# Deepening the gather ring and its lead over the tile loop, and unrolling the last stretch of tiles

A Trainium2 kernel in raw Bass, reviewed for correctness before it was run.

## The reference

~~~python
import numpy as np
import jax
import jax.numpy as jnp
def _softmax(x, axis=-1):
    return jax.nn.softmax(x, axis=axis)
def _gelu(x):
    return jax.nn.gelu(x, approximate=True)
def _silu(x):
    return jax.nn.silu(x)
def _sigmoid(x):
    return jax.nn.sigmoid(x)
def _layernorm(x, axis=-1, eps=1e-05):
    m = jnp.mean(x, axis=axis, keepdims=True)
    v = jnp.var(x, axis=axis, keepdims=True)
    return (x - m) / jnp.sqrt(v + eps)
def _scatter_add(tgt, idx, src, axis=0):
    return tgt.at[idx].add(src)
def _segment_sum(src, seg, n):
    return jax.ops.segment_sum(src, seg, n)
kernel_name = 'mk_gnn_resnorm_d1_gnn_r8_579c97'
def setup_inputs(seed: int=0):
    np.random.seed(seed)
    _w = jnp.asarray
    def _rec_inputs():
        import jax
        import jax.numpy as jnp
        _gk = jax.random.key(seed)
        x = -0.0001006 + 1 * jax.random.normal(jax.random.fold_in(_gk, 1), (6250, 96), jnp.float32)
        _s = jax.random.randint(jax.random.fold_in(_gk, 2), (50000,), 0, 6250, jnp.int32)
        _d = jax.random.randint(jax.random.fold_in(_gk, 3), (50000,), 0, 6250, jnp.int32)
        _loop = jnp.arange(6250, dtype=jnp.int32)
        src = jnp.concatenate([_s, _d, _loop])
        dst = jnp.concatenate([_d, _s, _loop])
        _o = jnp.argsort(dst, stable=True)
        src = src[_o]
        dst = dst[_o]
        return (x, src, dst)
    x, src, dst = _rec_inputs()
    def _L0_gnn_setup():
        import jax, jax.numpy as jnp
        import numpy as np
        N_NODES = 6250
        N_EDGES = 100000
        D_MODEL = 96
        HEADS = 4
        key = jax.random.key(seed)
        ks = jax.random.split(key, 6)
        scale = 1.0 / np.sqrt(D_MODEL)
        return {'embeds': jax.random.normal(ks[0], (N_NODES, D_MODEL), dtype=jnp.float32), 'qW': jax.random.normal(ks[1], (D_MODEL, D_MODEL), dtype=jnp.float32) * scale, 'kW': jax.random.normal(ks[2], (D_MODEL, D_MODEL), dtype=jnp.float32) * scale, 'vW': jax.random.normal(ks[3], (D_MODEL, D_MODEL), dtype=jnp.float32) * scale, 'rows': jax.random.randint(ks[4], (N_EDGES,), 0, N_NODES, dtype=jnp.int32), 'cols': jax.random.randint(ks[5], (N_EDGES,), 0, N_NODES, dtype=jnp.int32)}
    _L0_gnn_all = _L0_gnn_setup()
    _L0_gnn_in = {k: v for k, v in _L0_gnn_all.items() if k in ('qW', 'kW', 'vW')}
    del _L0_gnn_all
    return {'x': x, 'src': src, 'dst': dst, 'L0_gnn_qW': _L0_gnn_in['qW'], 'L0_gnn_kW': _L0_gnn_in['kW'], 'L0_gnn_vW': _L0_gnn_in['vW']}
def reference(x, src, dst, L0_gnn_qW, L0_gnn_kW, L0_gnn_vW):
    import jax
    import jax.numpy as jnp
    def _L0_gnn_ref(embeds, qW, kW, vW, rows, cols):
        import jax, jax.numpy as jnp
        import numpy as np
        N_NODES = 6250
        N_EDGES = 100000
        D_MODEL = 96
        HEADS = 4
        nvar, d = embeds.shape
        dh = d // HEADS
        e = rows.shape[0]
        q = (embeds[rows] @ qW).reshape(e, HEADS, dh)
        k = (embeds[cols] @ kW).reshape(e, HEADS, dh)
        v = (embeds[cols] @ vW).reshape(e, HEADS, dh)
        scores = jnp.clip(jnp.einsum('ehd,ehd->eh', q, k), -10.0, 10.0)
        exp_s = jnp.exp(scores)
        norms = jax.ops.segment_sum(exp_s, rows, num_segments=nvar)[rows]
        w = exp_s / (norms + 1e-08)
        res = jax.ops.segment_sum(w[:, :, None] * v, rows, num_segments=nvar).reshape(nvar, d)
        return embeds + res
    x = _layernorm(x + _L0_gnn_ref(x, L0_gnn_qW, L0_gnn_kW, L0_gnn_vW, src, dst), axis=-1)
    return x
_drawn_inputs = setup_inputs
def setup_inputs(seed=0):
    import zlib
    import numpy as np
    out = dict(_drawn_inputs(seed))
    spreads = {}
    factors = {}
    for name, (base, spread) in spreads.items():
        noise = np.random.default_rng([zlib.crc32(name.encode()), seed]).standard_normal(out[name].shape)
        drawn = base * np.exp(spread * noise) if base else spread * noise
        out[name] = jnp.asarray(drawn.astype(out[name].dtype))
    for name, factor in factors.items():
        out[name] = (out[name] * factor).astype(out[name].dtype)
    return out
~~~

## The kernel before

This version passed the check below.

Parts that the change does not touch are left out, as marked.

~~~python
import concourse.bass as bass
from concourse import mybir
from contextlib import ExitStack
def gnn(nc, x, src, dst, qW, kW, vW, out):
    f32, i32, u16 = mybir.dt.float32, mybir.dt.int32, mybir.dt.uint16
    f16, bf16 = mybir.dt.float16, mybir.dt.bfloat16
    ALU = mybir.AluOpType
    ACT = mybir.ActivationFunctionType
    AX = mybir.AxisListType
    P = 128
    N, D = x.shape
    E = src.shape[0]
    HEADS = 4
    DH = D // HEADS
    NB = (N + P - 1) // P
    LASTB = N - (NB - 1) * P
    EP, EC = 125, E // 125
    assert EP * EC == E
    RW = D + HEADS
    U = 5
    R = 8
    SU = 10
    KD = 4
    L = 2
    LS = (3, 4, 4, 4, 4)
    Y = 6
    GC = [140, 110, 130, 160, 160, 150]
    G = len(GC)
    assert sum(GC) == EC and all(c % SU == 0 for c in GC)
    PAD = NB * (P - 1)
    TS, GT, left = [], [], 0
    for g, c in enumerate(GC):
        held = EP * c + left
        TS.append((EP * c + min(left, PAD) + PAD) // P)
        if g < G - 1:
            GT.append((held - PAD) // P // U * U)
            left = held - P * GT[g]
        else:
            alone = -(-(held // P) // U) * U
    PAIRS = -(-NB // 2)
    assert PAIRS % U == 0
    MT = 2 * PAIRS
    GT.append(MT + alone)
    XC = PAD // P + U
    GW = [t + XC for t in GT[:-1]] + GT[-1:]
    NCH = -(-max(TS) // P)
    IW = P * NCH + 1
    assert XC <= min(GT) and max(GW) <= 3 * P and NCH <= 4
    H = SU
    GK = [c // H for c in GC]
    ROUNDS = [[(k, min(k + 10, K)) for k in range(0, K, 10)] for K in GK]
    TV0 = [sum(len(r) for r in ROUNDS[:g]) for g in range(G + 1)]
    KMAX = max(GK)
    C0 = [sum(GC[:g]) for g in range(G + 1)]
    V0 = [c // SU for c in C0]
    B0 = [sum(GT[:g]) // U for g in range(G + 1)]
    T0 = [b * U for b in B0]
    NT, NBT = T0[G], B0[G]
    NG = NBT - PAIRS // U
    MB = B0[G - 1]
    CMAX, TMAX = max(GC), max(TS)
    assert TMAX + 1 <= 512 and P * TMAX < 1 << 16 and IW >= max(GW)
    PC = 7
    NPC = NB // PC
    assert NPC * PC == NB
    PLAN = []
    def gathered(n):
        if not isinstance(n, int) or n >= MB + MT // U:
            return n - PAIRS // U
        return n if n < MB else MB + (n - MB) // 2
    def last_use(k):
        if k < MB:
            return k
        return MB + 2 * (k - MB) + 1 if k < MB + PAIRS // U else k + PAIRS // U
    def plan_iters(m, count, units=()):
        units = list(units) + [()] * (count - len(units))
        PLAN.append(("iters", m, 0, units))
        return m + count
    def plan_last(m):
        looped = max(m, MB + MT // U + 1)
        PLAN.append(("iters", m, 0, [()] * (looped - m)))
        reps = max(0, NBT - L - looped) // R
        PLAN.append(("loop", looped, reps))
        PLAN.append(("iters", looped + reps * R, 0, [()] * (NBT + 2 - looped - reps * R)))
    def shares(count, parts):
        return [count * k // parts for k in range(parts + 1)]
    def plan():
        def rank(g):
            return ([f"mark{i}" for i in range(4)] + [f"tally{r}" for r in range(len(ROUNDS[g]))]
                    + ["pair0", "pair1", "pair2", "pay", "count", "base0", "base1", "bounds"]
                    + [f"sel{i}" for i in range(7)] + ["table", "tree", "own"])
        between = {"mark3": (("lift", 0), ("lift", 1), ("project", 0)),
                   f"tally{len(ROUNDS[0]) - 1}": (("lift", 2),), "count": (("project", 1),),
                   "bounds": (("lift", 3), ("project", 2), ("lift", 4), ("project", 3)),
                   "table": (("lift", 5), ("project", 4), ("lift", 6), ("project", 5), ("project", 6))}
        for name in rank(0):
            PLAN.append(("piece", name, 0))
            for piece, i in between.get(name, ()):
                PLAN.append(("piece", piece, i))
        PLAN.append(("sort", 0, V0[0], V0[1]))
        for name in ("choose", "lower", "differ", "turn", "choice", "pick"):
            PLAN.append(("piece", name, 0))
        m = -L
        for g in range(1, G):
            end = B0[g] - LS[g - 1]
            count = end - m - 2
            names = rank(g) + ["choose"]
            units = V0[g + 1] - V0[g] + 1
            ranked = round(count * (105 * GC[g] + 12000) / (365 * GC[g] + 12000))
            at = shares(len(names), ranked)
            for k in range(ranked):
                m = plan_iters(m, 1)
                for name in names[at[k]:at[k + 1]]:
                    PLAN.append(("piece", name, g))
            at = shares(units, count - ranked)
            PLAN.append(("iters", m, g, [tuple(range(V0[g] + a, V0[g] + b)) for a, b in zip(at, at[1:])]))
            PLAN.append(("piece", "lower", g))
            m = plan_iters(m + count - ranked, 1)
            for name in ("differ", "turn", "choice"):
                PLAN.append(("piece", name, g))
            m = plan_iters(m, 1)
            PLAN.append(("piece", "pick", g))
            assert m == end
        plan_last(m)
    plan()
    kv_dram = nc.dram_tensor("kv_table", [NB * P, 2 * D], f32).ap()
    with ExitStack() as ctx:
        def sb(name, shape, dt):
            return ctx.enter_context(nc.sbuf_tensor(name, shape, dt))
        def pb(name, shape, dt):
            return ctx.enter_context(nc.psum_tensor(name, shape, dt))
        def sem(name):
            return ctx.enter_context(nc.semaphore(name))
        iota_i = sb("iota_i", [P, IW], i32)
        iota_f = sb("iota_f", [P, IW], f32)
        iota_s = sb("iota_s", [P, P, SU], f16)
        pos_h = sb("pos_h", [EP, GC[0]], f16)
        iota_u = sb("iota_u", [P, NB], u16)
        part_i = sb("part_i", [P, 1], i32)
        part_f = sb("part_f", [P, 1], f32)
        ident_f = sb("ident_f", [P, P], f32)
# ... lines 142 to 162 left out
        same_u = sb("same_u", [EP, CMAX], u16)
        steps_m = sb("steps_m", [P, max(NB * CMAX, 2 * NPC * PC * D)], f16)
        place_m = sb("place_m", [EP, max(14 * CMAX, 6 * P * SU)], u16)
        kst_m = sb("kst_m", [EP, NB * (KMAX + 2)], f16)
        kb_m = sb("kb_m", [EP, NB * (KMAX + 2)], u16)
# ... lines 168 to 183 left out
        after = sb("after", [NB, IW], f16)
        wafter = sb("wafter", [NB, max(GW)], f16)
        where = sb("where", [P, NCH], f32)
        whose = sb("whose", [P, NCH], f32)
        choice = sb("choice", [P, NCH, max(GW)], f16)
        broken = sb("broken", [P, NCH, NB], f16)
        goes_on = sb("goes_on", [NB, P * NCH], f16)
# ... lines 191 to 198 left out
        LW = P * SU
        held_b = ps_b_m[0:EP, :].bitcast(f16)[:, 0:3 * CMAX].rearrange("p (i c) -> p i c", i=3)
        def payload(g):
            return [(held_b if g else held)[:, i, 0:GC[g]] for i in range(3)]
        lhs_m = place_m[:, 0:6 * LW].bitcast(f16)
        lhs_1 = lhs_m[:, 0:2 * LW].rearrange("p (i q c) -> p i q c", i=2, c=SU)
        lhs_a = lhs_m[:, 2 * LW:4 * LW].rearrange("p (i q c) -> p i q c", i=2, c=SU)
        lhs_b = lhs_m[:, 4 * LW:6 * LW].rearrange("p (i q c) -> p i q c", i=2, c=SU)
        theta = steps_m[0:EP, 0:2 * SU * (TMAX + 1)].rearrange("p (i c t) -> p i c t", i=2, c=SU)
        cum_a = sb("cum_a", [P, max(TMAX + 1, max(GT))], f32)
        cum_b = sb("cum_b", [P, TMAX + 1], f32)
        bits_a = sb("bits_a", [P, max(GT)], i32)
        bits_b = sb("bits_b", [P, max(GT)], i32)
        spread_f = cum_a
        flip = sb("flip", [EP, CMAX], i32)
# ... lines 214 to 239 left out
        CH = PC * D
# ... lines 241 to 244 left out
        def end_bufs(memory, first):
            return [memory[:, i * CH:(i + 1) * CH].rearrange("p (b d) -> p b d", d=D)
                    for i in range(first, first + NPC)]
        xe = end_bufs(steps_m[:, 0:2 * NPC * CH].bitcast(f32), 0)
        yout = end_bufs(kv_m, 0)
        PARTS = [(0, 1), (1, 3), (3, 5), (5, NPC)]
        HALF = 4
# ... lines 252 to 256 left out
        ps_p = ps_r + ps_t
        ps_last = [ps_r[(NBT - 1) % R % 2]] + ps_q + ps_t
        s_x = [sem(f"s_x{i}") for i in range(4)]
        s_xe = [sem(f"s_xe{i}") for i in range(NPC)]
# ... lines 261 to 286 left out
        s_pos = sem("s_pos")
        s_lhs_a = sem("s_lhs_a")
        s_lhs = sem("s_lhs")
        s_half = sem("s_half")
        s_one_lhs = sem("s_one_lhs")
        s_theta = sem("s_theta")
        s_bin = sem("s_bin")
        s_dif = sem("s_dif")
        s_turn = sem("s_turn")
        s_turned = sem("s_turned")
        s_pick = sem("s_pick")
        s_choose = sem("s_choose")
        s_part = sem("s_part")
        s_zero = sem("s_zero")
        s_cum = sem("s_cum")
        s_sorted = sem("s_sorted")
        s_acc0 = sem("s_acc0")
        s_kv = [sem(f"s_kv{i}") for i in range(R)]
        s_oneT = sem("s_oneT")
        s_one = sem("s_one")
        s_onf = sem("s_onf")
        s_ot = sem("s_ot")
        s_q = sem("s_q")
        s_prod = sem("s_prod")
        s_score = sem("s_score")
        s_clip = sem("s_clip")
        s_exp = sem("s_exp")
        s_wv = sem("s_wv")
        s_res = sem("s_res")
        s_acc = sem("s_acc")
        s_den = sem("s_den")
        s_div = sem("s_div")
        s_var = sem("s_var")
        s_std = sem("s_std")
        s_inv = sem("s_inv")
        s_y = sem("s_y")
        s_ylast = sem("s_ylast")
        s_bn = sem("s_bn")
        s_last = sem("s_last")
        s_out = sem("s_out")
        s_past = sem("s_past")
        def wait(eng, s, v):
            if not (isinstance(v, int) and v <= 0):
                eng.wait_ge(s, v)
        def follow(eng, tiles, unit, pieces):
            for what in PLAN:
                if what[0] == "piece":
                    if what[1] in pieces:
                        pieces[what[1]](what[2])
                elif what[0] == "sort":
                    sort_stretch(eng, unit, *what[1:4])
                elif what[0] == "iters":
                    _, m0, g, units = what
                    for k, vs in enumerate(units):
                        late = eng is nc.tensor
                        sorts = [(g, v - late, (v - late) % 2) for v in vs if V0[g] <= v - late < V0[g + 1]]
                        tiles(m0 + k, (m0 + k) % R, sorts if unit else ())
                elif what[2]:
                    _, m0, reps = what
                    with eng.Fori(0, reps, 1) as i:
                        for k in range(R):
                            tiles(i * R + (m0 + k), (m0 + k) % R, ())
        def sort_stretch(eng, unit, g, v0, v1):
            if not unit:
                return
            a = min(v1, v0 + 2)
            b = a + max(0, v1 - 1 - a) // 2 * 2
            for v in range(v0, a):
                unit(g, v, v % 2)
            if b > a:
                with eng.Fori(a, b - 1, 2) as i:
                    for k in range(2):
                        unit(g, i + k, (a + k) % 2)
            for v in range(b, v1):
                unit(g, v, v % 2)
        def sums_of(g):
            return (ps_a, ps_b) if g == 0 else (ps_a[:, 0:256], ps_a[:, 256:512])
        def there(n):
            return not isinstance(n, int) or 0 <= n < NBT
        def blocks_of(engine, n):
            return nc.values_load_multi_w_load_instructions(
                blk_s[0:1, bass.ds(n * U, U)], engines=[engine], min_val=0, max_val=NB - 1,
                skip_runtime_bounds_check_because="clamped when the table is made")[1]
        block = ctx.enter_context(nc.Block())
        @block.sync
        def _(sp):
            def load_x(i, to, slot_sem):
                n = PC if i < NPC - 1 else PC - 1
                sp.dma_start(to[:, 0:n, :],
                             x[i * PC * P:(i * PC + n) * P, :].rearrange("(b p) d -> p b d", p=P)).then_inc(slot_sem, 16)
            src_rows = src.rearrange("(p c) -> p c", c=EC)
            sp.dma_start(src_i[:, 0:GC[0]], src_rows[:, 0:GC[0]]).then_inc(s_src[0], 16)
            load_x(0, xc[:, 0], s_x[0])
            for i, w in enumerate((qW, kW, vW)):
                sp.dma_start(w_all[:, i * D:(i + 1) * D], w).then_inc(s_w, 16)
            load_x(1, xc[:, 1], s_x[1])
            sp.dma_start(dst_i[:, :], dst.rearrange("(p c) -> p c", c=EC)).then_inc(s_dst, 16)
            for i in (2, 3):
                load_x(i, xc[:, i], s_x[i])
            sp.wait_ge(s_xpad, 1)
            sp.dma_start(xlast[0:LASTB, :], x[(NB - 1) * P:N, :]).then_inc(s_xl, 16)
            sp.dma_start(src_i[:, GC[0]:EC], src_rows[:, GC[0]:EC]).then_inc(s_src[1], 16)
            kv_rows = kv_dram.rearrange("(i b p) d -> i p b d", p=P, b=PC)
            for i in range(NPC):
                if i + 4 < NPC:
                    sp.wait_ge(s_xt, 2 * i + 2)
                    load_x(i + 4, xc[:, i % 4], s_x[i % 4])
                sp.wait_ge(s_prjc, PC * (i + 1))
                sp.dma_start(kv_rows[i], stg[:, i % 3, :, D:3 * D]).then_inc(s_kvst[i % 3], 16)
            sp.wait_ge(s_bin, V0[G])
            for i in range(NPC):
                load_x(i, xe[i], s_xe[i])
            for i in range(NPC):
                sp.wait_ge(s_y, min(i, NPC - 2) + 1)
                wait(sp, s_ylast, i - (NPC - 3))
                if i < NPC - 1:
                    sp.dma_start(out[i * PC * P:(i + 1) * PC * P, :].rearrange("(b p) d -> p b d", p=P),
                                 yout[i]).then_inc(s_out, 16)
                else:
                    sp.dma_start(out[i * PC * P:(NB - 1) * P, :].rearrange("(b p) d -> p b d", p=P),
                                 yout[i][:, 0:PC - 1, :]).then_inc(s_out, 16)
                    sp.dma_start(out[(NB - 1) * P:N, :], yout[i][0:LASTB, PC - 1, :]).then_inc(s_out, 16)
            sp.wait_ge(s_out, 16 * (NPC + 1))
        @block.gpsimd
        def _(pool):
            nc.gpsimd.iota(iota_i[:, :], [[1, IW]], base=0, channel_multiplier=0).then_inc(s_iota, 1)
            nc.gpsimd.iota(part_i[:, :], [[1, 1]], base=0, channel_multiplier=1).then_inc(s_iota, 1)
            nc.gpsimd.memset(ones_h[:, :], 1.0).then_inc(s_iota, 1)
            nc.gpsimd.memset(xlast[:, :], 0.0).then_inc(s_xpad, 1)
            for k, (a, b) in enumerate(((P * 8 - 1, 0), (-P * 8, 1), (-P * 8, 0), (P * 8, 0))):
                nc.gpsimd.memset(times_f[:, k:k + 1], float(a))
                last = nc.gpsimd.memset(plus_f[:, k:k + 1], float(b))
            last.then_inc(s_times, 1)
            nc.gpsimd.memset(dif[:, :, :], 0.0).then_inc(s_zero, 1)
            def copy_q(i):
                pool.wait_ge(s_prjc, PC * (i + 1))
# ... lines 423 to 430 left out
            for g in range(G):
                pool.wait_ge(s_sorted, g + 1)
                for n in range(B0[g], B0[g + 1] if g < G - 1 else NG):
                    nm = n % R
                    if n >= R:
                        pool.wait_ge(s_wv, last_use(n - R) + 1)
                    if Y <= n < MB:
                        pool.wait_ge(s_res, last_use(n - Y) + 1)
                    pool.sem_inc(s_past, 1)
                    for u in range(U):
                        nc.gpsimd.indirect_dma_start(
                            kv[:, nm, u, :], None, kv_dram,
                            bass.IndirectOffsetOnAxis(ap=dst_s[:, n * U + u:n * U + u + 1], axis=0)
                        ).then_inc(s_kv[nm], 16)
            pool.wait_ge(s_bin, V0[G])
            for i in range(NPC):
# ... lines 447 to 452 left out
        def _(pe):
# ... lines 454 to 465 left out
            def project(i):
                for j in range(PC):
                    b = i * PC + j
                    if j == 0 or j == 4:
                        pe.wait_ge(s_xtc, 2 * i + 1 + (j == 4))
                    if j == 0 and i == 0:
# ... lines 472 to 475 left out
            def tally(g, r):
                C, K = GC[g], GK[g]
# ... lines 478 to 521 left out
            def pick(g):
                w, parts = GW[g], [(k, min(P, TS[g] - k * P)) for k in range(-(-TS[g] // P))]
                pe.wait_ge(s_choose, g + 1)
                for i, ps in enumerate((ps_a, ps_b)):
# ... lines 526 to 529 left out
                    if g:
                        at = 0 if g < G - 1 else MT
                        last = nc.tensor.matmul(ps[:, at:at + XC], ident_h[:, :], over[:, i, :], start=False, stop=True)
                    if g < G - 1:
# ... lines 534 to 537 left out
            def unit(g, v, vm):
                w = TS[g] + 1
                first = isinstance(v, int) and v == V0[g]
                last = isinstance(v, int) and v == V0[g + 1] - 1
                if first:
                    pe.wait_ge(s_blk, g + 1)
                pe.wait_ge(s_theta, v + 1)
                for to, lhs, s_made in zip(sums_of(g), (lhs_a, lhs_b), (s_lhs_a, s_lhs)):
                    pe.wait_ge(s_made, v + 1)
                    for j in range(SU):
                        steps = theta_d[:, vm, :, j] if g == 0 and j < KD else theta[:, vm, j, 0:w]
                        mm = nc.tensor.matmul(to[:, 0:w], lhs[:, vm, :, j], steps,
                                              start=first and j == 0 and (g == 0 or lhs is lhs_a),
                                              stop=last and j == SU - 1 and (g == 0 or lhs is lhs_b))
                    if last and lhs is lhs_a:
                        mm.then_inc(s_half, 1)
                mm.then_inc(s_bin, 1)
            def tiles(m, mm, sorts):
                n, nm = m + 1, (mm + 1) % R
                if there(n):
                    blks = blocks_of(mybir.EngineType.PE, n)
                    if isinstance(n, int) and n == 0:
                        pe.wait_ge(s_qi, NPC)
                    pe.wait_ge(s_oneT, n + 1)
# ... lines 562 to 569 left out
                if there(n):
# ... lines 571 to 573 left out
                    for u in range(U):
                        final = isinstance(n, int) and n == NBT - 1
                        to = ps_last[u][:, 0:RW] if final else ps_r[nm % 2][:, u * RW:(u + 1) * RW]
                        last = nc.tensor.matmul(to, oneh[:, nm % 2, u, :], wv[:, nm % 2, u, :],
                                                start=True, stop=True)
                        if final:
                            last.then_inc(s_last, 1)
                    if not final:
                        last.then_inc(s_res, 1)
                n, nm = m + 2, (mm + 2) % R
# ... lines 584 to 590 left out
                for sort in sorts:
                    unit(*sort)
            follow(pe, tiles, unit, {"lift": transpose_x, "project": project, "count": count, "table": table, "turn": turn, "choice": pick,
                                     **{f"tally{r}": lambda g, r=r: tally(g, r) for r in range(max(len(r) for r in ROUNDS))}})
        @block.scalar
        def _(act):
# ... lines 597 to 616 left out
            def unit(g, v, vm, halves=(0, 1)):
                if isinstance(v, int) and v == V0[g]:
                    act.wait_ge(s_pos, g + 1)
                if 0 in halves:
# ... lines 621 to 629 left out
            def tally(g, r):
                K = GK[g]
# ... lines 632 to 649 left out
            def turn(g):
                wait(act, s_pick, 2 * g)
                for i, ps in enumerate((ps_a, ps_b)):
                    act.wait_ge(s_turn, 2 * g + i + 1)
                    nc.scalar.activation(turned[:, i, :, :], ps[:, 0:P * NCH].rearrange("p (k n) -> p k n", n=P),
                                         ACT.Copy).then_inc(s_turned, 1)
            def tiles(m, mm, sorts):
                if sorts:
                    unit(*sorts[0], halves=(0,))
# ... lines 659 to 678 left out
                for sort in sorts[1:]:
                    unit(*sort)
            follow(act, tiles, unit, {"lift": copy_xt, "project": project, "lower": lower, "turn": turn,
                                      **{f"tally{r}": lambda g, r=r: tally(g, r) for r in range(max(len(r) for r in ROUNDS))}})
            act.wait_ge(s_wv, NBT)
            def root(j):
                a, b = PARTS[j][0] * PC, PARTS[j][1] * PC
# ... lines 686 to 699 left out
        def _(dve):
# ... lines 701 to 720 left out
            def group_views(g):
                C, K = GC[g], GK[g]
                return (C, steps_m[0:EP, 0:NB * C].rearrange("p (b c) -> p b c", b=NB),
                        place_m[:, 0:14 * C].rearrange("p (b c) -> p b c", c=C),
                        kst_m[:, 0:NB * (K + 2)].rearrange("p (b k) -> p b k", b=NB),
# ... lines 726 to 756 left out
            def pair(g, i):
                C, K = GC[g], GK[g]
# ... lines 759 to 767 left out
            def count(g):
                K = GK[g]
# ... lines 770 to 782 left out
                link(nc.vector.tensor_copy(need[:, :], need_i[:, :]))
                link(nc.vector.tensor_tensor_scan(tend, need[:, :], need[:, :], 0.0, ALU.add, ALU.max))
                link(nc.vector.tensor_tensor(start, tend, need[:, :], ALU.subtract))
                link(nc.vector.scalar_tensor_tensor(firstp[:, :], start, float(P), ps_a[:, 0:NB],
# ... lines 787 to 796 left out
            def bounds(g):
# ... lines 798 to 803 left out
                if g == G - 1:
# ... lines 805 to 808 left out
                    link(nc.vector.tensor_tensor(whole[:, :], need[:, :], bits, ALU.subtract))
                link(nc.vector.tensor_tensor_scan(wend, whole[:, :], whole[:, :], 0.0, ALU.add, ALU.max))
                link(nc.vector.tensor_tensor(diag[:, :, :], ends[:, :, :],
                                             ident_f[:, 0:NB].unsqueeze(1).to_broadcast([P, 4, NB]), ALU.mult))
# ... lines 813 to 825 left out
            def table(g):
# ... lines 827 to 830 left out
                else:
                    nc.vector.tensor_copy(blk_s[0:1, T0[g] + MT:NT], ps_a[0:1, 0:alone])
                    nc.vector.tensor_scalar(in_turns(blk_s[0:1, T0[g]:T0[g] + MT]), by_half(iota_f[0:1, 0:MT]),
                                            float(NB - 1), None, ALU.min)
                if g < G - 1:
# ... lines 836 to 842 left out
                if g == 0:
                    nc.vector.tensor_scalar(extra[:, :], wlast, float(-GT[g]), None, ALU.add)
                elif g < G - 1:
                    nc.vector.scalar_tensor_tensor(extra[:, :], wlast, float(-GT[g]), extra[:, :], ALU.add, ALU.add)
                nc.vector.tensor_scalar(whose[:, :], to[:, :, 1], float(-P * 8), None, ALU.add).then_inc(s_blk, 1)
                dve.wait_ge(s_blk, g + 1)
            def in_turns(a):
                return a.rearrange("p (q h r) -> p q h r", h=2, r=U)
            def by_half(a):
                return a.rearrange("p (q r h) -> p q h r", h=2, r=U)
            def choose(g):
                for k in range(-(-TS[g] // P)):
                    w, at = (GW[g], 0) if g < G - 1 else (alone, MT)
                    nc.vector.tensor_scalar(choice[:, k, at:at + w], iota_f[:, 0:w], where[:, k:k + 1], None,
                                            ALU.is_equal)
                    if g == G - 1:
                        nc.vector.tensor_scalar(in_turns(choice[:, k, 0:MT]), by_half(iota_f[:, 0:MT]),
                                                whose[:, k:k + 1], None, ALU.is_equal)
                    else:
# ... lines 862 to 866 left out
            def base(g, i):
                K = GK[g]
                n = 4 if K > 20 else 2
                for q in range(n * i // 2, n * (i + 1) // 2):
                    b0, b1 = NB * q // n, NB * (q + 1) // n
                    a, b = b0 * (K + 2), b1 * (K + 2)
                    link(nc.vector.tensor_tensor_scan(kb_m[:, a:b], kst_m[:, a:b], kst_m[:, a:b],
                                                      0.0 if b0 == 0 else endp[0:EP, b0 - 1:b0], ALU.add, ALU.max))
            def select(g, i):
                C, steps, pl, _, kb = group_views(g)
# ... lines 877 to 905 left out
            def unit(g, v, vm, between=lambda i: None):
                if isinstance(v, int) and v == 0:
                    dve.wait_ge(s_wide, 1)
                wait(dve, s_bin, v - 1)
# ... lines 910 to 912 left out
                def spread(a):
                    return a[:, here].unsqueeze(1).to_broadcast([EP, P, SU])
                if g == 0:
                    nc.vector.tensor_tensor(theta_d[:, vm, :, :], iota_d[0:EP, :, :],
# ... lines 917 to 928 left out
            def differ(g):
                T = TS[g]
# ... lines 931 to 933 left out
                    dve.wait_ge(s_cum, 2 * g + i + 1)
                    nc.vector.tensor_tensor(dif[:, i, 0:T], cum[:, 0:T], cum[:, 1:T + 1],
                                            ALU.subtract).then_inc(s_dif, 1)
            def pick(g):
                T, t0 = GT[g], T0[g]
                to = loc_s[:, t0:t0 + T]
                a, b, pad = bits_a[:, 0:T], bits_b[:, 0:T], spread_f[:, 0:T]
                dve.wait_ge(s_pick, 2 * g + 1)
                link(nc.vector.tensor_copy(a, ps_a[:, 0:T]))
                at = iota_i[:, 0:T]
                link(nc.vector.tensor_scalar(at, a, 4, None, ALU.logical_shift_right))
                nc.vector.tensor_scalar(pad, at, 0.0, part_f[:, 0:1], ALU.is_equal, ALU.mult)
                nc.vector.tensor_copy(to, at)
                nc.vector.tensor_scalar(a, a, 14, 9, ALU.bitwise_and, ALU.logical_shift_left)
                dve.wait_ge(s_pick, 2 * g + 2)
                link(nc.vector.tensor_scalar(b, ps_b[:, 0:T], 0.5, None, ALU.mult))
                link(nc.vector.tensor_tensor(a, a, b, ALU.bitwise_or))
                if g == G - 1:
                    am, pm = in_turns(a[:, 0:MT]), in_turns(pad[:, 0:MT])
                    nc.vector.tensor_tensor(pm[:, :, 0, :], pm[:, :, 0, :], pm[:, :, 1, :], ALU.min)
                    link(nc.vector.tensor_tensor(am[:, :, 0, :], am[:, :, 0, :], am[:, :, 1, :], ALU.bitwise_or))
                    nc.vector.tensor_tensor(dst_s[:, t0:t0 + PAIRS].rearrange("p (q r) -> p q r", r=U),
                                            am[:, :, 0, :], pm[:, :, 0, :], ALU.add)
                    a, pad, t0, T = a[:, MT:], pad[:, MT:], t0 + PAIRS, alone
                nc.vector.tensor_tensor(dst_s[:, t0:t0 + T], a, pad, ALU.add).then_inc(s_sorted, 1)
                if g < G - 1:
                    for i, ps in enumerate((ps_a, ps_b)):
                        nc.vector.tensor_copy(over[:, i, :], ps[:, T:GW[g]])
                        last = nc.vector.tensor_copy(part[:, i, :], ps[0:NB, 3 * P:4 * P])
                    last.then_inc(s_part, 1)
                    dve.wait_ge(s_part, g + 1)
                dve.wait_ge(s_sorted, g + 1)
                if g == 0:
                    dve.wait_ge(s_acc0, 1)
            coming = {}
            def tiles(m, mm, sorts):
                def add_up(u):
                    n, nm = m - 2, (mm - 2) % R
                    if there(n):
                        wait(dve, s_acc, n * U + u)
                        from_ps = ps_r[nm % 2][:, u * RW:(u + 1) * RW]
                        if isinstance(n, int) and n == NBT - 1:
                            dve.wait_ge(s_last, u + 1)
                            from_ps = ps_last[u][:, 0:RW]
                        at = acc[:, bass.ds(blks[u], 1), :].rearrange("p a d -> p (a d)")
                        nc.vector.tensor_tensor(at, at, from_ps, ALU.add).then_inc(s_acc, 1)
                def build():
                    n, nm = m + 2, (mm + 2) % R
                    if there(n):
                        wait(dve, s_ot, n - 3)
                        wait(dve, s_onf, n - 3)
                        nc.vector.tensor_tensor(ohb[:, nm % 4, :, :], iota_t[:, :, :],
                                                loc_s[:, bass.ds(n * U, U)].unsqueeze(1).to_broadcast([P, P, U]),
                                                ALU.is_equal).then_inc(s_one, 1)
                def multiply():
                    n, nm = m, mm
                    if there(n):
                        k, km = gathered(n), (gathered(n) if isinstance(n, int) else nm - PAIRS // U) % R
                        dve.wait_ge(s_kv[km], (k - km) * (16 * U // R) + 16 * U)
                        dve.wait_ge(s_q, n + 1)
                        nc.vector.tensor_tensor(prod[:, nm % 2, :].rearrange("p (u d) -> p u d", u=U),
                                                ps_q[nm % 2][:, 0:U * D].rearrange("p (u d) -> p u d", u=U),
                                                kv[:, km, :, 0:D], ALU.mult).then_inc(s_prod, 1)
                def weigh():
                    n, nm = m - 1, (mm - 1) % R
                    if there(n):
                        km = (gathered(n) if isinstance(n, int) else nm - PAIRS // U) % R
                        dve.wait_ge(s_exp, n + 1)
                        nc.vector.tensor_tensor(
                            wv[:, nm % 2, :, 0:D].rearrange("p u (h d) -> p u h d", h=HEADS),
                            kv[:, km, :, D:2 * D].rearrange("p u (h d) -> p u h d", h=HEADS),
                            wv[:, nm % 2, :, D:RW].unsqueeze(3).to_broadcast([P, U, HEADS, DH]),
                            ALU.mult).then_inc(s_wv, 1)
                def reduce():
                    n, nm = m, mm
                    if there(n):
                        dve.wait_ge(s_prod, n + 1)
                        nc.vector.tensor_reduce(score[:, nm % 2, :],
                                                prod[:, nm % 2, :].rearrange("p (h d) -> p h d", d=DH),
                                                axis=AX.X, op=ALU.add).then_inc(s_score, 1)
                def clip():
                    n, nm = m, mm
                    if there(n):
                        dve.wait_ge(s_score, n + 1)
                        nc.vector.tensor_scalar(clipped[:, nm % 2, :], score[:, nm % 2, :], -10.0, 10.0,
                                                ALU.max, ALU.min).then_inc(s_clip, 1)
                blks = None
                if isinstance(m, int) and m >= NBT - 1:
                    if m == NBT - 1:
                        coming[m - 1] = blocks_of(mybir.EngineType.DVE, m - 1)
                        coming[m] = blocks_of(mybir.EngineType.DVE, m)
                    blks = coming[m - 2]
                    weigh()
                    if m - 2 < NBT - 1:
                        dve.wait_ge(s_res, m - 2 + 1)
                    for u in range(U):
                        add_up(u)
                    multiply()
                    reduce()
                    clip()
                    return
                if isinstance(m, int) and m == NBT - 2:
                    coming[m - 1] = blocks_of(mybir.EngineType.DVE, m - 1)
                multiply()
                weigh()
                if there(m - 2):
                    blks = blocks_of(mybir.EngineType.DVE, m - 2)
                    dve.wait_ge(s_res, m - 2 + 1)
                add_up(0)
                reduce()
                add_up(1)
                build()
                clip()
                add_up(2)
                if sorts:
                    unit(*sorts[0], between=lambda i: add_up(3 + i))
                    for sort in sorts[1:]:
                        unit(*sort)
                else:
                    add_up(3)
                    add_up(4)
            follow(dve, tiles, unit, {"count": count, "table": table, "own": own_position, "pay": pay,
                                      "bounds": bounds, "choose": choose, "differ": differ, "pick": pick,
                                      **{f"mark{i}": lambda g, i=i: mark(g, i) for i in range(4)},
# ... lines 1058 to 1114 left out
_INS = ['x', 'src', 'dst', 'L0_gnn_qW', 'L0_gnn_kW', 'L0_gnn_vW']
_OUTS = [((6250, 96), 'float32')]
def kernel(**inputs):
    import numpy as _np
    import concourse.bacc as _bacc
    from concourse import mybir as _mybir
    from concourse.bass_utils import run_bass_kernel_spmd as _run
    nc = _bacc.Bacc("TRN2", target_bir_lowering=False, num_devices=1)
    arrays, args = {}, []
    for name in _INS:
        a = _np.ascontiguousarray(inputs[name])
        arrays[f"in_{name}_dram"] = a
        args.append(nc.dram_tensor(f"in_{name}_dram", a.shape, _mybir.dt.from_np(a.dtype), kind="ExternalInput").ap())
    for i, (shape, dtype) in enumerate(_OUTS):
        dt = _mybir.dt.from_np(_np.dtype(dtype))
        args.append(nc.dram_tensor(f"out_{i}_dram", shape, dt, kind="ExternalOutput").ap())
    gnn(nc, *args)
    r = _run(nc, [arrays], core_ids=[0])
    got = tuple(r.results[0][f"out_{i}_dram"] for i in range(len(_OUTS)))
    return got[0]
~~~

## The change

The change gives the key/value gathers more time to land. The ring `kv` grows from 8 to 12 slots, the pool engine may run 10 tiles ahead of the scatter matmuls instead of 6, and each later group finishes its sort up to 8 tiles before its first tile is needed. Twelve does not divide 80, the semaphore count of one slot, so the register form of the wait no longer works. The last stretch is therefore unrolled, and slot numbers and wait values become plain integers.

~~~diff
--- before.py
+++ after.py
@@ -17,14 +17,14 @@
     EP, EC = 125, E // 125
     assert EP * EC == E
     RW = D + HEADS
     U = 5
-    R = 8
+    R = 12
     SU = 10
     KD = 4
     L = 2
-    LS = (3, 4, 4, 4, 4)
-    Y = 6
+    LS = (4, 6, 8, 8, 8)
+    Y = 10
     GC = [140, 110, 130, 160, 160, 150]
     G = len(GC)
     assert sum(GC) == EC and all(c % SU == 0 for c in GC)
     PAD = NB * (P - 1)
@@ -64,9 +64,9 @@
     NPC = NB // PC
     assert NPC * PC == NB
     PLAN = []
     def gathered(n):
-        if not isinstance(n, int) or n >= MB + MT // U:
+        if n >= MB + MT // U:
             return n - PAIRS // U
         return n if n < MB else MB + (n - MB) // 2
     def last_use(k):
         if k < MB:
@@ -76,13 +76,9 @@
         units = list(units) + [()] * (count - len(units))
         PLAN.append(("iters", m, 0, units))
         return m + count
     def plan_last(m):
-        looped = max(m, MB + MT // U + 1)
-        PLAN.append(("iters", m, 0, [()] * (looped - m)))
-        reps = max(0, NBT - L - looped) // R
-        PLAN.append(("loop", looped, reps))
-        PLAN.append(("iters", looped + reps * R, 0, [()] * (NBT + 2 - looped - reps * R)))
+        PLAN.append(("iters", m, 0, [()] * (NBT + 2 - m)))
     def shares(count, parts):
         return [count * k // parts for k in range(parts + 1)]
     def plan():
         def rank(g):
@@ -340,13 +336,8 @@
                     for k, vs in enumerate(units):
                         late = eng is nc.tensor
                         sorts = [(g, v - late, (v - late) % 2) for v in vs if V0[g] <= v - late < V0[g + 1]]
                         tiles(m0 + k, (m0 + k) % R, sorts if unit else ())
-                elif what[2]:
-                    _, m0, reps = what
-                    with eng.Fori(0, reps, 1) as i:
-                        for k in range(R):
-                            tiles(i * R + (m0 + k), (m0 + k) % R, ())
         def sort_stretch(eng, unit, g, v0, v1):
             if not unit:
                 return
             a = min(v1, v0 + 2)
@@ -361,9 +352,9 @@
                 unit(g, v, v % 2)
         def sums_of(g):
             return (ps_a, ps_b) if g == 0 else (ps_a[:, 0:256], ps_a[:, 256:512])
         def there(n):
-            return not isinstance(n, int) or 0 <= n < NBT
+            return 0 <= n < NBT
         def blocks_of(engine, n):
             return nc.values_load_multi_w_load_instructions(
                 blk_s[0:1, bass.ds(n * U, U)], engines=[engine], min_val=0, max_val=NB - 1,
                 skip_runtime_bounds_check_because="clamped when the table is made")[1]
@@ -987,18 +978,18 @@
                                                 ALU.is_equal).then_inc(s_one, 1)
                 def multiply():
                     n, nm = m, mm
                     if there(n):
-                        k, km = gathered(n), (gathered(n) if isinstance(n, int) else nm - PAIRS // U) % R
-                        dve.wait_ge(s_kv[km], (k - km) * (16 * U // R) + 16 * U)
+                        k, km = gathered(n), gathered(n) % R
+                        dve.wait_ge(s_kv[km], 16 * U * (k // R + 1))
                         dve.wait_ge(s_q, n + 1)
                         nc.vector.tensor_tensor(prod[:, nm % 2, :].rearrange("p (u d) -> p u d", u=U),
                                                 ps_q[nm % 2][:, 0:U * D].rearrange("p (u d) -> p u d", u=U),
                                                 kv[:, km, :, 0:D], ALU.mult).then_inc(s_prod, 1)
                 def weigh():
                     n, nm = m - 1, (mm - 1) % R
                     if there(n):
-                        km = (gathered(n) if isinstance(n, int) else nm - PAIRS // U) % R
+                        km = gathered(n) % R
                         dve.wait_ge(s_exp, n + 1)
                         nc.vector.tensor_tensor(
                             wv[:, nm % 2, :, 0:D].rearrange("p u (h d) -> p u h d", h=HEADS),
                             kv[:, km, :, D:2 * D].rearrange("p u (h d) -> p u h d", h=HEADS),
~~~

## The check

The check is the build for the chip, then a run in the instruction-level simulator with its race detector on. The run must end, and the outputs must be finite and agree with the reference within bounds. The ways it can end:

A. it passes
B. a data race: two accesses to the same memory (SBUF, PSUM or DRAM) that nothing orders, a PSUM bank conflict among them
C. a semaphore race: a wait that different increments can meet, or an increment or clear that is not ordered with a wait and can change what the wait sees
D. deadlock or hang: instructions wait on each other for ever, whether the build finds the cycle, the simulator stops, or the run times out
E. NaN or inf turns up in an output or on the way
F. wrong values: finite, but they differ from the reference by more than the check allows
G. a read of memory that was never written or still holds another tile's data, or an access out of bounds
H. the build refuses the kernel: no space, an operand or instruction that the hardware rules do not allow, or a check of the builder such as low-precision accumulation
I. the chip stops the program with an error

## The review, before the run

**Derived numbers.** NB = 49, `GT` = [85, 110, 125, 155, 155, 250], `B0` = [0, 17, 39, 64, 95, 126, 176], NBT = 176, NG = 171, MB = 126, `MT // U` = 10, `PAIRS // U` = 5.

**Ring slots and `s_kv`.** The pool gathers block k into slot `n % R`. Each use of a slot adds 5 × 16 = 80 to its semaphore. DVE waits with `16 * U * (k // R + 1)`, which is 80 for k = 0..11 and 160 for k = 12..23. The old form needed `16 * U // R` to be exact; at 12 it would round to 6, and that form is gone from `multiply`.

A slot is refilled only after `pool.wait_ge(s_wv, last_use(n - R) + 1)`. The weighing of a tile follows its multiply through `s_prod`, `s_score`, `s_clip` and `s_exp`, so both readers of the slot are finished. The next round's increments therefore cannot meet an earlier round's wait.

**Paired tiles.** `gathered(126..135)` gives k = 126..130, each twice, and `last_use(126..130)` gives 127, 129, ..., 135. From n = 136 on, k = n − 5 and `last_use(k) = k + 5`. The two functions agree over the whole range. Gather 138 waits for `s_wv >= 128`, which does not depend on it.

**Throttle.** `Y <= n < MB` makes gather n wait for `s_res >= n - 9`. That increment belongs to tile n − 10, so there is no cycle. For n < 10 there is no wait, and those slots are new.

**Modular indices.** `nm % 2` and `nm % 4` need R to be a multiple of 4, and 12 is. For m = −2, mm = 10 and the build slot is 0. `(NBT - 1) % R % 2` stays 1, so `ps_last` is the same.

**Plan.** The ends become 13, 33, 56, 87, 118, with counts 13, 18, 21, 29, 29. `assert m == end` holds each time. Ranked iterations are 6, 8, 9, 12, 12, leaving 7, 10, 12, 17, 17 iterations for 12, 14, 17, 17, 16 unit entries, so at most two per iteration.

Group 1 now has several two-unit iterations in a row. DVE's second unit v+1 waits for `s_bin >= v`, which PE's first late unit v−1 in the same iteration supplies from data made one iteration earlier. No cycle results.

`build` reads `loc_s` two tiles ahead, and the smallest lead is 4, so `pick` has always written it.

**Unrolled end.** `plan_last(118)` covers m = 118..177. Nothing puts a `"loop"` entry in PLAN any more, so `there` and `gathered` see only integers. The `coming` loads at m = 174 and 175 still supply m = 175..177.

**Gather descriptors.** Up to 60 indirect DMAs of 128 rows may be outstanding. The Trainium skill's DMA page gives nine descriptors per engine for a 128-partition transfer. At that rate this is about 540 entries of 16 bytes, roughly 8.6 KB against a 16 KiB carveout.

**Tail alias.** `yout` covers 4704 floats of `kv_m`, within the first five slots, as before. ACT's tail follows `act.wait_ge(s_wv, NBT)`, and every gather has been waited on by then. DVE's own tail is in omitted code that the change leaves alone.

**Numerics.** Tile order, accumulation order and dtypes do not change.

**Least trust.** SBUF space deserves the least trust. The ring grows from 30720 to 46080 bytes per partition. The SBUF page of the Trainium skill leaves about 208 KiB usable. `acc`, `steps_m` and `place_m` are already large, and several allocations are not shown, so the total cannot be closed from the text. Sixteen slots would have kept the old wait formula exact; choosing 12 suggests that space was budgeted. The second doubt is `s_past`: the pool increments it, but no shown line waits on it, so a hidden wait tied to Y or the lead could stall.

Chances: A 79%, B 2%, C 2%, D 4%, E 0.5%, F 1.5%, G 1%, H 9%, I 1%.

Forecast: A.

## The result

The version passed the check. It also gave the right result on a Trainium2 chip.

## An earlier try

An earlier version of this change failed with a semaphore race:

~~~text
SemaphoreRace: DVE (I-19018) waits for semaphore $157 s_kv0 >= 152, which can be met part-way through Pool (I-345) (incremented it to 96), Pool (I-348) (incremented it to 112), Pool (I-351) (incremented it to 128), Pool (I-354) (incremented it to 144), Pool (I-357) (incremented it to 160): on hardware the wait may pass before all of it has landed.
~~~

From that version to this one:

~~~diff
--- before.py
+++ after.py
@@ -59,35 +59,31 @@
     NG = NBT - PAIRS // U
     MB = B0[G - 1]
     CMAX, TMAX = max(GC), max(TS)
     assert TMAX + 1 <= 512 and P * TMAX < 1 << 16 and IW >= max(GW)
     PC = 7
     NPC = NB // PC
     assert NPC * PC == NB
     PLAN = []
     def gathered(n):
-        if not isinstance(n, int) or n >= MB + MT // U:
+        if n >= MB + MT // U:
             return n - PAIRS // U
         return n if n < MB else MB + (n - MB) // 2
     def last_use(k):
         if k < MB:
             return k
         return MB + 2 * (k - MB) + 1 if k < MB + PAIRS // U else k + PAIRS // U
     def plan_iters(m, count, units=()):
         units = list(units) + [()] * (count - len(units))
         PLAN.append(("iters", m, 0, units))
         return m + count
     def plan_last(m):
-        looped = max(m, MB + MT // U + 1)
-        PLAN.append(("iters", m, 0, [()] * (looped - m)))
-        reps = max(0, NBT - L - looped) // R
-        PLAN.append(("loop", looped, reps))
-        PLAN.append(("iters", looped + reps * R, 0, [()] * (NBT + 2 - looped - reps * R)))
+        PLAN.append(("iters", m, 0, [()] * (NBT + 2 - m)))
     def shares(count, parts):
         return [count * k // parts for k in range(parts + 1)]
     def plan():
         def rank(g):
             return ([f"mark{i}" for i in range(4)] + [f"tally{r}" for r in range(len(ROUNDS[g]))]
                     + ["pair0", "pair1", "pair2", "pay", "count", "base0", "base1", "bounds"]
                     + [f"sel{i}" for i in range(7)] + ["table", "tree", "own"])
         between = {"mark3": (("lift", 0), ("lift", 1), ("project", 0)),
                    f"tally{len(ROUNDS[0]) - 1}": (("lift", 2),), "count": (("project", 1),),
@@ -335,40 +331,35 @@
                         pieces[what[1]](what[2])
                 elif what[0] == "sort":
                     sort_stretch(eng, unit, *what[1:4])
                 elif what[0] == "iters":
                     _, m0, g, units = what
                     for k, vs in enumerate(units):
                         late = eng is nc.tensor
                         sorts = [(g, v - late, (v - late) % 2) for v in vs if V0[g] <= v - late < V0[g + 1]]
                         tiles(m0 + k, (m0 + k) % R, sorts if unit else ())
-                elif what[2]:
-                    _, m0, reps = what
-                    with eng.Fori(0, reps, 1) as i:
-                        for k in range(R):
-                            tiles(i * R + (m0 + k), (m0 + k) % R, ())
         def sort_stretch(eng, unit, g, v0, v1):
             if not unit:
                 return
             a = min(v1, v0 + 2)
             b = a + max(0, v1 - 1 - a) // 2 * 2
             for v in range(v0, a):
                 unit(g, v, v % 2)
             if b > a:
                 with eng.Fori(a, b - 1, 2) as i:
                     for k in range(2):
                         unit(g, i + k, (a + k) % 2)
             for v in range(b, v1):
                 unit(g, v, v % 2)
         def sums_of(g):
             return (ps_a, ps_b) if g == 0 else (ps_a[:, 0:256], ps_a[:, 256:512])
         def there(n):
-            return not isinstance(n, int) or 0 <= n < NBT
+            return 0 <= n < NBT
         def blocks_of(engine, n):
             return nc.values_load_multi_w_load_instructions(
                 blk_s[0:1, bass.ds(n * U, U)], engines=[engine], min_val=0, max_val=NB - 1,
                 skip_runtime_bounds_check_because="clamped when the table is made")[1]
         block = ctx.enter_context(nc.Block())
         @block.sync
         def _(sp):
             def load_x(i, to, slot_sem):
                 n = PC if i < NPC - 1 else PC - 1
@@ -982,28 +973,28 @@
                     if there(n):
                         wait(dve, s_ot, n - 3)
                         wait(dve, s_onf, n - 3)
                         nc.vector.tensor_tensor(ohb[:, nm % 4, :, :], iota_t[:, :, :],
                                                 loc_s[:, bass.ds(n * U, U)].unsqueeze(1).to_broadcast([P, P, U]),
                                                 ALU.is_equal).then_inc(s_one, 1)
                 def multiply():
                     n, nm = m, mm
                     if there(n):
-                        k, km = gathered(n), (gathered(n) if isinstance(n, int) else nm - PAIRS // U) % R
-                        dve.wait_ge(s_kv[km], (k - km) * (16 * U // R) + 16 * U)
+                        k, km = gathered(n), gathered(n) % R
+                        dve.wait_ge(s_kv[km], 16 * U * (k // R + 1))
                         dve.wait_ge(s_q, n + 1)
                         nc.vector.tensor_tensor(prod[:, nm % 2, :].rearrange("p (u d) -> p u d", u=U),
                                                 ps_q[nm % 2][:, 0:U * D].rearrange("p (u d) -> p u d", u=U),
                                                 kv[:, km, :, 0:D], ALU.mult).then_inc(s_prod, 1)
                 def weigh():
                     n, nm = m - 1, (mm - 1) % R
                     if there(n):
-                        km = (gathered(n) if isinstance(n, int) else nm - PAIRS // U) % R
+                        km = gathered(n) % R
                         dve.wait_ge(s_exp, n + 1)
                         nc.vector.tensor_tensor(
                             wv[:, nm % 2, :, 0:D].rearrange("p u (h d) -> p u h d", h=HEADS),
                             kv[:, km, :, D:2 * D].rearrange("p u (h d) -> p u h d", h=HEADS),
                             wv[:, nm % 2, :, D:RW].unsqueeze(3).to_broadcast([P, U, HEADS, DH]),
                             ALU.mult).then_inc(s_wv, 1)
                 def reduce():
                     n, nm = m, mm
                     if there(n):
~~~

## Which parts matter

Each of these was run through the same check:

- the change without its part at lines 21 to 21 (from `R = 8`) of the kernel before: passed the check
- the change without its part at lines 25 to 26 (from `LS = (3, 4, 4, 4, 4)`) of the kernel before: passed the check
- the change without its part at lines 991 to 1000 (from `k, km = gathered(n), (gathered(n) if isinstance(n, int) else nm - PAIR`) of the kernel before: failed with a semaphore race ("SemaphoreRace: DVE (I-20562) waits for semaphore $157 s_kv0 >= 152, which can be met part-way through Pool (I-345) (incremented it to 96), Pool (I-348) (incremented it to 112), Pool (I-351) (incremented it to 128), Pool (I-354) (incremented it to 144), Pool (I-357) (incremented it to 160): on hardware the wait may pass before all of it has landed.")

## Why

**The wait on a slot's semaphore decides.** A block is five indirect gathers (U = 5). Each ends in `.then_inc(s_kv[nm], 16)`, so one use of a slot adds 80. The new wait is `dve.wait_ge(s_kv[km], 16 * U * (k // R + 1))`. It asks for 80 at the first use of a slot, 160 at the second, and so on, which is exactly the total after that use.

The old wait was `(k - km) * (16 * U // R) + 16 * U`. With R = 8 the factor is 80 // 8 = 10, and the formula is exact. With R = 12 the factor is 80 // 12 = 6, because the division rounds down. For k = 12 in slot 0 it gives 12 × 6 + 80 = 152, where 160 is needed. That is the number in the earlier try's message, `s_kv0 >= 152`.

A value of 152 means that 72 of the second use's 80 steps have arrived. The Trainium skill's DMA page says a DMA's sixteen engines finish independently and each adds one. The wait could therefore pass while some of the block's data is still outstanding. The shortfall grows by 8 with each turn of the ring. At k = 120 the old form asks for 800, which the ten earlier turns alone supply, so nothing of the new block need have landed (counted by hand, not run).

**The left-out runs agree.** With the slot and wait lines of `multiply` and `weigh` put back, the same `s_kv0 >= 152` race returns, although the last stretch is already unrolled. For integer tiles the old and new `km` expressions give the same slot, so the wait value is what differs. With R back at 8 the kernel passes, since the new formula is exact for any R. With the old `LS` and `Y` it passes too.

**An exact total is safe only if the next use cannot add early.** `pool.wait_ge(s_wv, last_use(n - R) + 1)` holds a refill until the last tile that reads the slot has been weighed. That tile's `multiply` comes earlier in the chain s_prod, s_score, s_clip, s_exp. While DVE waits for 160 on slot 0, no third-turn increment can exist. For blocks from 129 on, where the `Y` wait no longer holds the pool back, waiting for `last_use(n - R)` without the + 1 would let a refill start one tile early and overwrite values that `weigh` has still to read (not run).

**Paired tiles.** `gathered` maps tiles 126 to 135 onto blocks 126 to 130, two tiles each, and later tiles onto n − 5. `last_use` returns the second tile of each pair and then k + 5. The two agree over the whole range. Had `last_use` named the first tile of a pair, the slot could be refilled before the second tile was weighed (not run).

**Other indices taken modulo R.** `tiles` receives `(m0 + k) % R`, and the code then uses `nm % 2` and `nm % 4`. Twelve is a multiple of four, so these turn over without a jump. Ten would divide 80 but would break `ohb[:, nm % 4, :, :]` at the wrap (not run).

**The longer lead.** Groups now end at tiles 13, 33, 56, 87 and 118, and `assert m == end` checks each. A group's sort needs only tiles below that point, whose gathers belong to earlier groups. Neither `pool.wait_ge(s_sorted, g + 1)` nor the `Y` wait then closes a cycle.

**Space.** The passing build settles that the longer ring fits.

**Not settled.** No run keeps the register loop with R = 12 and a corrected wait. The stated need for unrolling rests on 80 / 12 not being a whole number. No timing is shown, so whether the longer lead helps is open.

## On a chip

More gathers may be outstanding on the Pool queue, and the Trainium skill's hang page names too many descriptors for the SBUF carveout as a cause of hangs. Nothing shown says whether the simulator models that limit. The run on a Trainium2 chip gave the right result, so no such hang occurred in that run.

## The review in hindsight

The forecast was right, and the deciding step came early: "The old form needed `16 * U // R` to be exact; at 12 it would round to 6, and that form is gone from `multiply`." That is exactly the race of the earlier try. The review then closed the other half, that the next round's increments cannot meet an earlier wait, by quoting the `s_wv` line.

Two supports were weak. The descriptor estimate borrowed nine entries per engine from a plain 1 MiB transfer and applied it to indirect gathers, which no shown text covers. "choosing 12 suggests that space was budgeted" is a guess, not evidence about SBUF. The space could not be totalled from the shown lines, so keeping some chance for H was fair.

## What to carry to other kernels

When a ring's length changes, evaluate every wait value that was derived from it with the new number, above all one that holds an integer division such as `16 * U // R`. If the length no longer divides the count of one slot, count whole turns instead, as `16 * U * (k // R + 1)` does, and check the second use of slot 0. A wait on DMAs that share a semaphore must ask for the full total, and the refill must be held back until the slot's last reader has finished, which here is `weigh` of the last tile that uses the block and not the `multiply` that waits.
